# A change to a kernel

A Trainium2 kernel in Tile for eight cores. Each change is traced through the code before it is run; then its result is given, and at the end why.

## The inputs

From the reference program:

~~~python
kernel_name = 'mk_metaformer_d1_conv_nchw1024_568e23'
~~~

The reference program's inputs, by name, type and shape, before any split over the cores:

~~~text
x: bfloat16 [16, 1024, 12, 16]
L0_conv_cheb: bfloat16 [3, 1024, 1024]
L0_conv_W1: bfloat16 [12]
L0_conv_W2: bfloat16 [16, 12]
L0_conv_W3: bfloat16 [16]
L0_conv_bs: bfloat16 [1, 1024, 1024]
L0_conv_Vs: bfloat16 [1024, 1024]
L0_conv_U1: bfloat16 [1024]
L0_conv_U2: bfloat16 [16, 1024]
L0_conv_U3: bfloat16 [16]
L0_conv_be: bfloat16 [1, 12, 12]
L0_conv_Ve: bfloat16 [12, 12]
L0_conv_Theta: bfloat16 [3, 16, 16]
L0_ffn_W_base: bfloat16 [1024, 1024]
L0_ffn_b_base: bfloat16 [1024]
L0_ffn_gate_W: bfloat16 [10, 1024]
L0_ffn_gate_b: bfloat16 [10]
L0_ffn_lora_down: bfloat16 [10, 4, 1024]
L0_ffn_lora_up: bfloat16 [10, 1024, 4]
~~~

## The kernel

This version passes the check below. Lines that stand in the diff are not repeated here, as marked.

~~~python
from concourse import mybir
import concourse.bass as bass
from concourse.libnrt import PhysicalAddress
from concourse.masks import make_identity
from concourse.replica_groups import get_dma_mask_from_physical, logical_to_physical_core_id
ACT = mybir.ActivationFunctionType
OP = mybir.AluOpType
AX = mybir.AxisListType
ET = mybir.EngineType
BF = mybir.dt.bfloat16
F32 = mybir.dt.float32
PSUM = bass.MemoryType.PSUM
def input_shard_spec():
    return {"x": (("core_a", "core_b", "hbm"), None, None, None)}
def peer(arm, r):
    return logical_to_physical_core_id(arm.logical - arm.logical % 8 + r, arm.node_id_4)
def kernel(tc, ins, outs):
    nc = tc.nc
    x = ins["x"]
    full = lambda h: h[(slice(None),) * len(h.shape)]
    g = lambda n: full(ins["L0_conv_" + n])
    f = lambda n: full(ins["L0_ffn_" + n])
    out = outs[0]
    outv = out.rearrange("(r b) (p t) h w -> b p r (t h w)", b=2, t=8)
# ... lines 25 to 30 stand in the diff
        sm = es.enter_context(tc.tile_pool(name="sm", bufs=2))
        big = es.enter_context(tc.tile_pool(name="big", bufs=3, space=PSUM))
        acc = es.enter_context(tc.tile_pool(name="acc", bufs=2, space=PSUM))
# ... lines 34 to 39 stand in the diff
        gbr = cst.tile([1, 10], BF, name="gbr")
        bet = cst.tile([12, 12], BF, name="bet")
        ver = cst.tile([12, 12], BF, name="ver")
        bb = cst.tile([128, 8], BF, name="bb")
        sig = [reg.tile([128, 8, 1024], BF, name="sig%d" % b, offset=16384 * b) for b in range(2)]
        lupraw = reg.tile([106, 4096], BF, name="lupraw", offset=16384)
        glraw = reg.tile([50, 1024], BF, name="glraw", offset=24576)
        ust = reg.tile([17, 1024], BF, name="ust", offset=26624)
# ... lines 48 to 55 stand in the diff
        nc.gpsimd.dma_start(out=fst[:, 0:1], in_=g("U3").unsqueeze(1))
        nc.gpsimd.dma_start(out=fst[:, 1:2], in_=g("W3").unsqueeze(1))
        nc.sync.dma_start(out=w1r[:], in_=g("W1").unsqueeze(0))
# ... lines 59 to 176 stand in the diff
            nc.vector.tensor_reduce(em[:], ep[0:12, 0:12], axis=AX.X, op=OP.max, negate=True)
# ... lines 178 to 305 stand in the diff
            nc.vector.tensor_tensor(va[:], mb[:, 0:192], mb[:, 0:192], op=OP.mult)
# ... lines 307 to 329 stand in the diff
                nc.vector.tensor_scalar(n1[0:n], t8[0:n, 0:1], -1.0, None, op0=OP.mult)
                ex = sm.tile([128, 10], F32, name="ex")
                nc.scalar.activation(ex[0:n], lg[0:n], ACT.Exp, bias=n1[0:n], scale=1.0)
                mk = sm.tile([128, 10], F32, name="mk")
                nc.vector.tensor_scalar(mk[0:n], lg[0:n], t8[0:n, 1:2], None, op0=OP.is_ge)
                wu = sm.tile([128, 10], F32, name="wu")
                nc.vector.tensor_tensor(wu[0:n], ex[0:n], mk[0:n], op=OP.mult)
                ws = sm.tile([128, 1], F32, name="ws")
# ... lines 338 to 367 stand in the diff
                        dst = peer(arm, 0)
                        pa = PhysicalAddress.from_phys(dst, node_id=arm.node_id_4)
                        cc.remote_dma(land[:, arm.logical % 8 - 1], obf, remote_sem=cc.sems[0], pid=pa.pnc, routing_id=pa.rid, dma_engine_mask=get_dma_mask_from_physical(arm.pa.phys, dst))
                    else:
                        cc.wait_entry_barrier(synchronizes=[land[:]])
# ... lines 373 to 431 stand in the diff
~~~

## The check

Each version is built for the chip and then run in the instruction-level simulator with its race detector on. The run must end, and the outputs must be finite and agree with the reference within bounds. A version can fail by a data race, a semaphore race, a deadlock, NaN or inf, wrong values, a read of memory that it has not written, or a refusal by the build. The simulator fills memory that was never written with NaN and refuses most reads of bytes that still belong to an earlier tile. Tile gives a tile its slot at its first write; tiles of one tag take their slots in the order in which the code first writes them, while other ready work may be reordered; a deadlock over slots is found when the kernel is built.

## Change 1, to the kernel above

~~~diff
--- before.py
+++ after.py
@@ -25,6 +25,7 @@
     import contextlib
     es = contextlib.ExitStack()
     with es:
+        es.enter_context(tc.manual_schedule(engines={ET.PE, ET.DVE, ET.Activation, ET.Pool, ET.SP}))
         cst = es.enter_context(tc.tile_pool(name="cst", bufs=1))
         reg = es.enter_context(tc.tile_pool(name="reg", bufs=1))
         wk = es.enter_context(tc.tile_pool(name="wk", bufs=2))
@@ -34,6 +35,19 @@
         bigt = lambda: big.tile([128, 1024], F32, tag="big", name="bigt")
         trt = lambda: acc.tile([128, 1024], BF, tag="acc", name="trt")
         acct = lambda: acc.tile([128, 512], F32, tag="acc", name="acct")
+        idb = cst.tile([128, 128], BF, name="idb")
+        make_identity(nc, idb[:])
+        ones = cst.tile([128, 128], BF, name="ones")
+        nc.vector.memset(ones[:], 1.0)
+        nhalf = cst.tile([128, 1], F32, name="nhalf")
+        nc.vector.memset(nhalf[:], -0.5)
+        onesn = cst.tile([128, 128], BF, name="onesn")
+        nc.vector.memset(onesn[:], 1.0 / 1024.0)
+        dum = cst.tile([1, 2], F32, name="dum")
+        nc.vector.memset(dum[:], 0.0)
+        tsel = cst.tile([96, 2, 12], F32, name="tsel")
+        nc.vector.memset(tsel[:], 0.0)
+        nc.scalar.activation(dum[:, 0:1], dum[:, 0:1], ACT.Exp)
         xs = cst.tile([128, 2, 8, 192], BF, name="xs")
         fst = cst.tile([16, 62], BF, name="fst")
         w1r = cst.tile([1, 12], BF, name="w1r")
@@ -48,8 +62,8 @@
         vt = reg.tile([128, 8, 1024], BF, name="vt", offset=32768)
         cheb = cst.tile([128, 3, 8, 1024], BF, name="cheb")
         bst = cst.tile([128, 8, 1024], BF, name="bst", tag="bsw")
+        nc.scalar.dma_start(out=ust[1:17], in_=g("U2"))
         nc.sync.dma_start(out=xs[:, 0], in_=x[0].rearrange("(t p) a c -> p t (a c)", p=128))
-        nc.scalar.dma_start(out=ust[1:17], in_=g("U2"))
         nc.scalar.dma_start(out=ust[0:1], in_=g("U1").unsqueeze(0))
         nc.sync.dma_start(out=fst[:, 2:14], in_=g("W2"))
         nc.scalar.dma_start(out=fst[:, 14:62].rearrange("f (k o) -> f k o", k=3), in_=g("Theta").rearrange("k f o -> f k o"))
@@ -59,118 +73,137 @@
         nc.scalar.dma_start(out=bet[:], in_=g("be")[0])
         nc.sync.dma_start(out=ver[:], in_=g("Ve"))
         bsr = g("bs")[0].rearrange("(t p) m -> p t m", p=128)
-        for h in range(2):
+        def load_bs(h):
             nc.sync.dma_start(out=bst[:, :, 512 * h : 512 * h + 512], in_=bsr[:, :, 512 * h : 512 * h + 512])
+        load_bs(0)
         Vs = g("Vs")
         for t in range(8):
             nc.sync.dma_start_transpose(out=vt[:, t], in_=Vs[:, 128 * t : 128 * t + 128])
+        load_bs(1)
         chr_ = g("cheb").rearrange("k (t p) m -> p k t m", p=128)
         def load_cheb(q):
             for k in range(3):
                 nc.sync.dma_start(out=cheb[:, k, :, q * 256 : (q + 1) * 256], in_=chr_[:, k, :, q * 256 : (q + 1) * 256])
         load_cheb(0)
-        nc.sync.dma_start(out=xs[:, 1], in_=x[1].rearrange("(t p) a c -> p t (a c)", p=128))
-        for q in range(1, 4):
-            load_cheb(q)
         nc.gpsimd.dma_start(out=gbr[:], in_=f("gate_b").unsqueeze(0))
         nc.gpsimd.dma_start(out=bb[:], in_=f("b_base").rearrange("(p t) -> p t", t=8))
         nc.gpsimd.dma_start(out=glraw[0:10], in_=f("gate_W"))
         nc.gpsimd.dma_start(out=glraw[10:50], in_=f("lora_down").rearrange("e r d -> (e r) d"))
         for r in range(4):
             nc.gpsimd.dma_start(out=lupraw[32 * r : 32 * r + 10], in_=f("lora_up").rearrange("e o r -> e (o r)"))
-        idb = cst.tile([128, 128], BF, name="idb")
-        make_identity(nc, idb[:])
+        nc.sync.dma_start(out=xs[:, 1], in_=x[1].rearrange("(t p) a c -> p t (a c)", p=128))
+        for q in range(1, 4):
+            load_cheb(q)
+        xT = [cst.tile([97, 1024], BF, name="xT%d" % c) for c in range(2)]
+        nc.gpsimd.memset(xT[0][96:97], 1.0)
+        nc.gpsimd.memset(xT[1][96:97], 1.0)
+        pf = [cst.tile([96, 2, 3, 32], F32, name="pf%d" % c) for c in range(2)]
+        hw = [cst.tile([128, 4, 32], BF, name="hw%d" % c) for c in range(2)]
+        for c in range(2):
+            nc.gpsimd.memset(pf[c][:], 0.0)
+            nc.gpsimd.memset(hw[c][:], 0.0)
+        lupT = cst.tile([128, 1024], BF, name="lupT")
+        nc.gpsimd.memset(lupT[:], 0.0)
         idf = cst.tile([128, 128], F32, name="idf")
         nc.vector.tensor_copy(idf[:], idb[:])
-        ones = cst.tile([128, 128], BF, name="ones")
-        nc.vector.memset(ones[:], 1.0)
-        nhalf = cst.tile([128, 1], F32, name="nhalf")
-        nc.vector.memset(nhalf[:], -0.5)
-        onesn = cst.tile([128, 128], BF, name="onesn")
-        nc.vector.memset(onesn[:], 1.0 / 1024.0)
         a16 = cst.tile([128, 8], F32, name="a16")
         nc.vector.tensor_reduce(a16[:], idf[:].rearrange("p (a b) -> p a b", b=16), axis=AX.X, op=OP.add)
         fm = cst.tile([128, 16], F32, name="fm")
         nc.vector.tensor_reduce(fm[:], idf[:].rearrange("p (a b) -> p b a", b=16), axis=AX.X, op=OP.add)
-        tsel = cst.tile([96, 2, 12], F32, name="tsel")
-        nc.vector.memset(tsel[:], 0.0)
         for c in range(2):
             nc.vector.tensor_copy(tsel[:, c, 6 * c : 6 * c + 6], a16[0:96, 0:6])
         fmT = cst.tile([16, 6, 16], BF, name="fmT")
         nc.vector.tensor_copy(fmT[:], idb[0:16, 0:16].unsqueeze(1).to_broadcast([16, 6, 16]))
-        pst = acct()
-        nc.tensor.matmul(pst[0:96, 0:62], lhsT=fmT[:].rearrange("p a b -> p (a b)"), rhs=fst[:], start=True, stop=True)
-        nc.tensor.matmul(pst[0:128, 64:76], lhsT=ones[0:1, :], rhs=w1r[:], start=True, stop=True)
+        ut = cst.tile([128, 8, 17], BF, name="ut")
+        su = cst.tile([96, 17], F32, name="su")
         frep = cst.tile([96, 62], F32, name="frep")
-        nc.vector.tensor_copy(frep[:], pst[0:96, 0:62])
         w1b = cst.tile([96, 12], F32, name="w1b")
-        nc.vector.tensor_copy(w1b[:], pst[0:96, 64:76])
         u3s = cst.tile([96, 2, 12], F32, name="u3s")
-        nc.vector.tensor_scalar(u3s[:], tsel[:], frep[:, 0:1], None, op0=OP.mult)
-        vet_p = trt()
-        nc.tensor.transpose(vet_p[0:12, 0:12], ver[:], idb[0:12, 0:12])
         vet = cst.tile([12, 12], F32, name="vet")
-        nc.vector.tensor_copy(vet[:], vet_p[0:12, 0:12])
-        up = trt()
-        for t in range(8):
-            nc.tensor.transpose(up[:, t * 32 : t * 32 + 17], ust[:, 128 * t : 128 * t + 128], idb[0:17, 0:17])
-        ut = cst.tile([128, 8, 17], BF, name="ut")
-        nc.vector.tensor_copy(ut[:], up[:].rearrange("p (t c) -> p t c", c=32)[:, 0:8, 0:17])
-        sup = acct()
-        for t in range(8):
-            nc.tensor.matmul(sup[:, 0:17], lhsT=ones[:], rhs=ut[:, t], start=t == 0, stop=t == 7)
-        su = cst.tile([96, 17], F32, name="su")
-        nc.vector.tensor_copy(su[:], sup[0:96, 0:17])
-        lhsA = cst.tile([76, 1024], BF, name="lhsA")
-        rhsA = cst.tile([76, 1024], BF, name="rhsA")
-        nc.gpsimd.memset(lhsA[:], 0.0)
-        nc.gpsimd.memset(rhsA[:], 0.0)
+        def consts_a():
+            up = trt()
+            for t in range(8):
+                nc.tensor.transpose(up[:, t * 32 : t * 32 + 17], ust[:, 128 * t : 128 * t + 128], idb[0:17, 0:17])
+            nc.vector.tensor_copy(ut[:], up[:].rearrange("p (t c) -> p t c", c=32)[:, 0:8, 0:17])
+        def consts_b():
+            pst = acct()
+            nc.tensor.matmul(pst[0:96, 0:62], lhsT=fmT[:].rearrange("p a b -> p (a b)"), rhs=fst[:], start=True, stop=True)
+            nc.tensor.matmul(pst[0:128, 64:76], lhsT=ones[0:1, :], rhs=w1r[:], start=True, stop=True)
+            nc.vector.tensor_copy(frep[:], pst[0:96, 0:62])
+            nc.vector.tensor_copy(w1b[:], pst[0:96, 64:76])
+            nc.vector.tensor_scalar(u3s[:], tsel[:], frep[:, 0:1], None, op0=OP.mult)
+            vet_p = trt()
+            nc.tensor.transpose(vet_p[0:12, 0:12], ver[:], idb[0:12, 0:12])
+            nc.vector.tensor_copy(vet[:], vet_p[0:12, 0:12])
+            sup = acct()
+            for t in range(8):
+                nc.tensor.matmul(sup[:, 0:17], lhsT=ones[:], rhs=ut[:, t], start=t == 0, stop=t == 7)
+            nc.vector.tensor_copy(su[:], sup[0:96, 0:17])
+        lhsA = cst.tile([96, 1024], BF, name="lhsA")
+        rhsA = cst.tile([96, 1024], BF, name="rhsA")
+        Cs = [cst.tile([97, 576], BF, name="C%d" % c) for c in range(2)]
+        Y = [None, None]
         def front(b):
-            xT, mv, rs, nm = [], [], [], []
+            rs, nm = [], []
+            mv = sm.tile([96, 2, 2], F32, name="mv")
             for c in range(2):
                 xp = trt()
                 for t in range(8):
                     nc.tensor.transpose(xp[0:96, t * 128 : (t + 1) * 128], xs[:, b, t, 96 * c : 96 * c + 96], idb[:])
-                xc = cst.tile([97, 1024], BF, name="xT%d" % c, tag="xT%d" % c)
-                nc.scalar.copy(xc[0:96], xp[0:96])
-                nc.gpsimd.memset(xc[96:97], 1.0)
+                    if t == 3:
+                        yield
+                nc.scalar.copy(xT[c][0:96], xp[0:96])
                 st = sm.tile([96, 2, 6], F32, name="st")
                 nc.vector.bn_stats(st[:, 0], xp[0:96, 0:512])
                 nc.vector.bn_stats(st[:, 1], xp[0:96, 512:1024])
-                m = sm.tile([96, 2], F32, name="mv")
-                nc.vector.bn_aggr(m[:], st[:].rearrange("p a b -> p (a b)"))
-                r = sm.tile([96, 1], F32, name="rs")
-                nc.vector.tensor_scalar(r[:], m[:, 1:2], 1e-6, None, op0=OP.add)
-                nc.gpsimd.tensor_tensor(r[:], r[:], nhalf[0:96], op=OP.pow)
-                n = sm.tile([96, 1], F32, name="nm")
-                nc.vector.tensor_scalar(n[:], m[:, 0:1], -1.0, None, op0=OP.mult)
-                xT.append(xc), rs.append(r), nm.append(n)
+                nc.vector.bn_aggr(mv[:, c], st[:].rearrange("p a b -> p (a b)"))
+                yield
+            r2 = sm.tile([96, 2], F32, name="r2")
+            nc.vector.tensor_scalar(r2[:], mv[:, :, 1], 1e-6, None, op0=OP.add)
+            nc.gpsimd.tensor_tensor(r2[:], r2[:], nhalf[0:96].to_broadcast([96, 2]), op=OP.pow)
+            n2 = sm.tile([96, 2], F32, name="n2")
+            nc.vector.tensor_scalar(n2[:], mv[:, :, 0], -1.0, None, op0=OP.mult)
+            rs = [r2[:, c : c + 1] for c in range(2)]
+            nm = [n2[:, c : c + 1] for c in range(2)]
+            nb = sm.tile([96, 2], BF, name="nb")
+            nc.vector.tensor_copy(nb[:], n2[:])
+            if b == 0:
+                consts_b()
             gp = acct()
             for c in range(2):
                 for t in range(8):
                     nc.tensor.matmul(gp[0:96, 32 * c : 32 * c + 17], lhsT=xs[:, b, t, 96 * c : 96 * c + 96], rhs=ut[:, t], start=t == 0, stop=t == 7)
-            gl, da = [], []
-            for c in range(2):
-                gt = sm.tile([96, 17], F32, name="gt")
-                nc.vector.scalar_tensor_tensor(gt[:], su[:], nm[c][:], gp[0:96, 32 * c : 32 * c + 17], op0=OP.mult, op1=OP.add)
-                nc.vector.tensor_scalar(gt[:], gt[:], rs[c][:], None, op0=OP.mult)
+            yield
+            gt = sm.tile([96, 2, 17], F32, name="gt")
+            da = []
+            for c in range(2):
+                nc.vector.scalar_tensor_tensor(gt[:, c], su[:], nm[c], gp[0:96, 32 * c : 32 * c + 17], op0=OP.mult, op1=OP.add)
+            for c in range(2):
+                nc.vector.tensor_scalar(gt[:, c], gt[:, c], rs[c], None, op0=OP.mult)
                 d = sm.tile([96, 16], F32, name="da")
-                nc.vector.tensor_scalar(d[:], fm[0:96], gt[:, 0:1], None, op0=OP.mult)
-                gl.append(gt), da.append(d)
+                nc.vector.tensor_scalar(d[:], fm[0:96], gt[:, c, 0:1], None, op0=OP.mult)
+                da.append(d)
+            yield
+            yield
             hp = acct()
             for c in range(2):
                 nc.tensor.matmul(hp[0:16, 0:12], lhsT=da[c][:], rhs=tsel[:, c], start=c == 0, stop=c == 1)
             for c in range(2):
-                nc.tensor.matmul(hp[0:16, 16:28], lhsT=gl[c][:, 1:17], rhs=u3s[:, c], start=c == 0, stop=c == 1)
+                nc.tensor.matmul(hp[0:16, 16:28], lhsT=gt[:, c, 1:17], rhs=u3s[:, c], start=c == 0, stop=c == 1)
             ah = sm.tile([16, 28], F32, name="ah")
             nc.vector.tensor_copy(ah[:, 0:12], hp[0:16, 0:12])
             nc.vector.tensor_copy(ah[:, 16:28], hp[0:16, 16:28])
+            yield
+            yield
             pp = acct()
             nc.tensor.matmul(pp[0:12, 0:12], lhsT=ah[:, 0:12], rhs=ah[:, 16:28], start=True, stop=True)
             sg = sm.tile([12, 12], F32, name="sg")
             nc.vector.tensor_tensor(sg[:], pp[0:12, 0:12], bet[:], op=OP.add)
             nc.scalar.activation(sg[:], sg[:], ACT.Tanh, scale=0.5)
             nc.vector.tensor_scalar(sg[:], sg[:], 0.5, 0.5, op0=OP.mult, op1=OP.add)
+            yield
+            yield
+            yield
             ep = acct()
             nc.tensor.matmul(ep[0:12, 0:12], lhsT=sg[:], rhs=vet[:], start=True, stop=True)
             em = sm.tile([12, 1], F32, name="em")
@@ -178,128 +211,188 @@
             ee = sm.tile([12, 12], F32, name="ee")
             esum = sm.tile([12, 1], F32, name="esum")
             nc.scalar.activation(ee[:], ep[0:12, 0:12], ACT.Exp, bias=em[:], scale=1.0, accum_out=esum[:])
+            if b == 0:
+                nc.scalar.activation(dum[:, 1:2], dum[:, 1:2], ACT.Sigmoid)
             nc.vector.reciprocal(esum[:], esum[:])
             eb = sm.tile([12, 12, 16], F32, name="eb")
             nc.vector.tensor_scalar(eb[:], ee[:].unsqueeze(2).to_broadcast([12, 12, 16]), esum[:], None, op0=OP.mult)
+            yield
+            yield
+            yield
             rp = acct()
-            er, PLf, PLh, PLl = [], [], [], []
             for c in range(2):
                 nc.tensor.matmul(rp[0:96, 16 * c : 16 * c + 12], lhsT=eb[:, 6 * c : 6 * c + 6].rearrange("p a b -> p (a b)"), rhs=idf[0:12, 0:12], start=True, stop=True)
-            for c in range(2):
-                e = sm.tile([96, 12], F32, name="er")
-                nc.vector.tensor_scalar(e[:], rp[0:96, 16 * c : 16 * c + 12], rs[c][:], None, op0=OP.mult)
-                ew = sm.tile([96, 12], F32, name="ew")
-                ewr = sm.tile([96, 1], F32, name="ewr")
-                nc.vector.tensor_tensor(ew[:], e[:], w1b[:], op=OP.mult)
-                nc.vector.tensor_reduce(ewr[:], ew[:], axis=AX.X, op=OP.add)
-                pf = sm.tile([96, 4, 32], F32, name="pf")
-                nc.gpsimd.memset(pf[:], 0.0)
-                nc.vector.tensor_scalar(pf[:, 0:2, 0:12], frep[:, 2:14].unsqueeze(1).to_broadcast([96, 2, 12]), ewr[:], None, op0=OP.mult)
-                nc.vector.tensor_scalar(pf[:, 2:4, 0:12], e[:].unsqueeze(1).to_broadcast([96, 2, 12]), frep[:, 1:2], None, op0=OP.mult)
-                ph = sm.tile([96, 128], BF, name="ph")
-                pf2 = pf[:].rearrange("p a b -> p (a b)")
-                nc.vector.tensor_copy(ph[:], pf2)
-                pl = sm.tile([96, 128], BF, name="pl")
-                nc.vector.tensor_tensor(pl[:], pf2, ph[:], op=OP.subtract)
-                er.append(e), PLf.append(pf2), PLh.append(ph), PLl.append(pl)
-            bp = acct()
-            for c in range(2):
-                nc.tensor.matmul(bp[:, 0:1], lhsT=PLf[c], rhs=nm[c][:], start=c == 0, stop=c == 1)
-            bl = sm.tile([128, 1], F32, name="bl")
-            nc.vector.tensor_copy(bl[:], bp[:, 0:1])
-            lp = bigt()
-            for h in range(2):
-                hs = slice(h * 512, (h + 1) * 512)
-                i = 0
-                for c in range(2):
-                    for P in (PLh, PLl):
-                        nc.tensor.matmul(lp[:, hs], lhsT=P[c][:], rhs=xT[c][0:96, hs], start=i == 0, stop=i == 3)
-                        i += 1
-            nc.scalar.activation(lhsA[0:44], lp[0:44], ACT.Identity, bias=bl[0:44], scale=1.0)
-            rtmp = wk.tile([128, 1024], BF, name="rtmp", tag="eT")
-            nc.scalar.activation(rhsA[0:44], lp[64:108], ACT.Identity, bias=bl[64:108], scale=1.0)
-            nc.scalar.activation(rtmp[64:76], lp[64:76], ACT.Identity, bias=bl[64:76], scale=1.0)
-            nc.vector.tensor_copy(lhsA[64:76], lhsA[0:12])
-            nc.vector.scalar_tensor_tensor(lhsA[32:44], lp[32:44], bl[32:44], lhsA[32:44], op0=OP.add, op1=OP.subtract)
-            nc.vector.scalar_tensor_tensor(rhsA[64:76], lp[64:76], bl[64:76], rtmp[64:76], op0=OP.add, op1=OP.subtract)
-            return xT, er, nm
-        def makeC(xT, er, nm):
-            C = []
-            for c in range(2):
-                cc = cst.tile([97, 576], BF, name="C%d" % c, tag="C%d" % c)
+            er = sm.tile([96, 2, 12], F32, name="er")
+            ew = sm.tile([96, 2, 12], F32, name="ew")
+            ewr = sm.tile([96, 2], F32, name="ewr")
+            for c in range(2):
+                nc.vector.tensor_scalar(er[:, c], rp[0:96, 16 * c : 16 * c + 12], rs[c], None, op0=OP.mult)
+            nc.vector.tensor_tensor(ew[:], er[:], w1b[:].unsqueeze(1).to_broadcast([96, 2, 12]), op=OP.mult)
+            nc.vector.tensor_reduce(ewr[:], ew[:], axis=AX.X, op=OP.add)
+            ph, pl = [], []
+            for c in range(2):
+                nc.vector.tensor_scalar(pf[c][:, 0, :, 0:12], frep[:, 2:14].unsqueeze(1).to_broadcast([96, 3, 12]), ewr[:, c : c + 1], None, op0=OP.mult)
+                nc.vector.tensor_scalar(pf[c][:, 1, :, 0:12], er[:, c].unsqueeze(1).to_broadcast([96, 3, 12]), frep[:, 1:2], None, op0=OP.mult)
+                h_ = sm.tile([96, 2, 96], BF, name="ph")
+                l_ = sm.tile([96, 2, 96], BF, name="pl")
+                pfv = pf[c][:].rearrange("p a r k -> p a (r k)")
+                nc.vector.tensor_copy(h_[:], pfv)
+                nc.vector.tensor_tensor(l_[:], pfv, h_[:], op=OP.subtract)
+                ph.append(h_), pl.append(l_)
+            for c in range(2):
                 for k in range(3):
                     nc.gpsimd.tensor_tensor(
-                        cc[0:96, 192 * k : 192 * (k + 1)].rearrange("p (u o) -> p u o", o=16),
-                        er[c][:].unsqueeze(2).to_broadcast([96, 12, 16]),
+                        Cs[c][0:96, 192 * k : 192 * (k + 1)].rearrange("p (u o) -> p u o", o=16),
+                        er[:, c].unsqueeze(2).to_broadcast([96, 12, 16]),
                         frep[:, 14 + 16 * k : 30 + 16 * k].unsqueeze(1).to_broadcast([96, 12, 16]),
                         op=OP.mult,
                     )
-                C.append(cc)
-            nb = sm.tile([96, 2], BF, name="nb")
-            for c in range(2):
-                nc.vector.tensor_copy(nb[:, c : c + 1], nm[c][:])
+            for _ in range(6 * b):
+                yield
+            bp = acct()
+            for a in range(2):
+                for c in range(2):
+                    nc.tensor.matmul(bp[0:96, a : a + 1], lhsT=pf[c][:, a].rearrange("p r k -> p (r k)"), rhs=nm[c], start=c == 0, stop=c == 1)
+            bl = sm.tile([96, 2], F32, name="bl")
+            nc.vector.tensor_copy(bl[:], bp[0:96, 0:2])
+            for h in range(2):
+                hs = slice(h * 512, (h + 1) * 512)
+                lp = bigt()
+                for a in range(2):
+                    for c in range(2):
+                        for P in (ph, pl):
+                            nc.tensor.matmul(lp[0:96, 512 * a : 512 * a + 512], lhsT=P[c][:, a], rhs=xT[c][0:96, hs], start=(c == 0 and P is ph), stop=(c == 1 and P is pl))
+                            yield
+                L, R = lp[:, 0:512], lp[:, 512:1024]
+                nc.scalar.activation(lhsA[:, hs], L[0:96], ACT.Identity, bias=bl[:, 0:1], scale=1.0)
+                nc.scalar.activation(rhsA[:, hs], R[0:96], ACT.Identity, bias=bl[:, 1:2], scale=1.0)
+                nc.vector.scalar_tensor_tensor(lhsA[32:44, hs], L[32:44], bl[32:44, 0:1], lhsA[32:44, hs], op0=OP.add, op1=OP.subtract)
+                nc.vector.scalar_tensor_tensor(rhsA[64:76, hs], R[64:76], bl[64:76, 1:2], rhsA[64:76, hs], op0=OP.add, op1=OP.subtract)
+                if b == 0:
+                    yield
             for h in range(2):
                 bp2 = acct()
                 for c in range(2):
-                    nc.tensor.matmul(bp2[96:97, 0:288], lhsT=nb[:, c : c + 1], rhs=C[c][0:96, 288 * h : 288 * h + 288], start=c == 0, stop=c == 1, tile_position=(0, 96))
-                nc.vector.tensor_copy(C[1][96:97, 288 * h : 288 * h + 288], bp2[96:97, 0:288])
-            return C
-        def yproj(xT, C):
-            y = cst.tile([128, 8, 3, 192], BF, name="ysb", tag="ysb")
+                    nc.tensor.matmul(bp2[96:97, 0:288], lhsT=nb[:, c : c + 1], rhs=Cs[c][0:96, 288 * h : 288 * h + 288], start=c == 0, stop=c == 1, tile_position=(0, 96))
+                yield
+                nc.vector.tensor_copy(Cs[1][96:97, 288 * h : 288 * h + 288], bp2[96:97, 0:288])
+        def yproj(b):
+            y = Y[b] = cst.tile([128, 8, 3, 192], BF, name="ysb%d" % b, tag="ysb")
             for t in range(8):
-                yp = bigt()
+                yv = y[:, t].rearrange("p k a -> p (k a)")
                 for h in range(2):
+                    yp = acct()
                     ns = slice(288 * h, 288 * h + 288)
                     ts = slice(128 * t, 128 * t + 128)
-                    nc.tensor.matmul(yp[:, 512 * h : 512 * h + 288], lhsT=xT[0][0:96, ts], rhs=C[0][0:96, ns], start=True, stop=False)
-                    nc.tensor.matmul(yp[:, 512 * h : 512 * h + 288], lhsT=xT[1][0:97, ts], rhs=C[1][0:97, ns], start=False, stop=True)
-                nc.scalar.copy(y[:, t].rearrange("p k a -> p (k a)").rearrange("p (h n) -> p h n", h=2), yp[:].rearrange("p (h n) -> p h n", h=2)[:, :, 0:288])
-            return y
+                    nc.tensor.matmul(yp[:, 0:288], lhsT=xT[0][0:96, ts], rhs=Cs[0][0:96, ns], start=True, stop=False)
+                    nc.tensor.matmul(yp[:, 0:288], lhsT=xT[1][0:97, ts], rhs=Cs[1][0:97, ns], start=False, stop=True)
+                    nc.scalar.copy(yv[:, ns], yp[:, 0:288])
+                    if b == 0 or h:
+                        yield
+        def prods0():
+            for t in range(0, 8, 2):
+                zp = bigt()
+                for u in range(2):
+                    us = slice(512 * u, 512 * u + 512)
+                    nc.tensor.matmul(zp[:, us], lhsT=idb[:], rhs=bst[:, t + u, 0:512], start=True, stop=False)
+                    nc.tensor.matmul(zp[:, us], lhsT=lhsA[0:76, 128 * (t + u) : 128 * (t + u) + 128], rhs=rhsA[0:76, 0:512], start=False, stop=True)
+                nc.scalar.activation(sig[0][:, t : t + 2, 0:512], zp[:].rearrange("p (u n) -> p u n", u=2), ACT.Sigmoid)
+                yield
         def prods(b, h):
             hs = slice(h * 512, (h + 1) * 512)
             for t in range(0, 8, 2):
                 zp = bigt()
                 for u in range(2):
-                    nc.tensor.matmul(zp[:, 512 * u : 512 * u + 512], lhsT=lhsA[:, 128 * (t + u) : 128 * (t + u) + 128], rhs=rhsA[:, hs], start=True, stop=True)
-                nc.vector.tensor_tensor(sig[b][:, t : t + 2, hs], zp[:].rearrange("p (u n) -> p u n", u=2), bst[:, t : t + 2, hs], op=OP.add)
-            for t in range(0, 8, 4):
-                nc.scalar.activation(sig[b][:, t : t + 4, hs], sig[b][:, t : t + 4, hs], ACT.Sigmoid)
-        def stile(b, s):
+                    nc.tensor.matmul(zp[:, 512 * u : 512 * u + 512], lhsT=lhsA[0:76, 128 * (t + u) : 128 * (t + u) + 128], rhs=rhsA[0:76, hs], start=True, stop=True)
+                    yield
+                sv = sig[b][:, t : t + 2, hs]
+                nc.vector.tensor_tensor(sv, zp[:].rearrange("p (u n) -> p u n", u=2), bst[:, t : t + 2, hs], op=OP.add)
+                if b == 0:
+                    nc.scalar.activation(sv, sv, ACT.Sigmoid)
+                    if t == 6:
+                        nc.scalar.activation(dum[:, 0:1], dum[:, 0:1], ACT.Exp)
+                else:
+                    yield
+        def sigs(b, h):
+            sv = sig[b][:, :, 512 * h : 512 * h + 512]
+            nc.scalar.activation(sv[:, 0:4], sv[:, 0:4], ACT.Sigmoid)
+            nc.scalar.activation(sv[:, 4:8], sv[:, 4:8], ACT.Sigmoid)
+            nc.scalar.activation(dum[:, 0:1], dum[:, 0:1], ACT.Exp)
+            yield
+        ED, MR = {}, {}
+        def S(i):
+            b, s = divmod(i, 8)
             sp = bigt()
             vs = slice(128 * s, 128 * s + 128)
             for t in range(8):
                 for h in range(2):
                     hs = slice(h * 512, (h + 1) * 512)
                     nc.tensor.matmul(sp[:, hs], lhsT=sig[b][:, t, vs], rhs=vt[:, t, hs], start=t == 0, stop=t == 7)
+                yield
             nmx = sm.tile([128, 1], F32, name="nmx")
             nc.vector.tensor_reduce(nmx[:], sp[:], axis=AX.X, op=OP.max, negate=True)
             eT = wk.tile([128, 1024], BF, name="eT")
-            den = sm.tile([128, 1], F32, name="den", bufs=3)
+            den = sm.tile([128, 1], F32, name="den", bufs=4)
             nc.scalar.activation(eT[:], sp[:], ACT.Exp, bias=nmx[:], scale=1.0, accum_out=den[:])
+            E = wk.tile([128, 8, 128], BF, name="E")
+            nc.sync.dma_start_transpose(out=E[:], in_=eT[:])
+            ED[i] = E, den
+        def Mk(i):
+            E, den = ED.pop(i)
+            s = i % 8
+            M = wk.tile([128, 3, 8, 128], BF, name="M", bufs=3)
+            vs = slice(128 * s, 128 * s + 128)
+            nc.gpsimd.tensor_tensor(M[:, 2], E[:], cheb[:, 2, :, vs], op=OP.mult)
             rd = sm.tile([128, 1], F32, name="rd", bufs=4)
             nc.vector.reciprocal(rd[:], den[:])
-            E = wk.tile([128, 8, 128], BF, name="E")
-            nc.sync.dma_start_transpose(out=E[:], in_=eT[:])
-            M = wk.tile([128, 3, 8, 128], BF, name="M", bufs=3)
-            for k in range(3):
+            for k in range(2):
                 nc.vector.tensor_tensor(M[:, k], E[:], cheb[:, k, :, vs], op=OP.mult)
-            return M, rd
-        def ctile(b, s, M, rd, y, xx, x1A):
+            MR[i] = M, rd
+        xx = [wk.tile([128, 8, 2, 192], BF, name="xx%d" % b, bufs=1) for b in range(2)]
+        x1A = [wk.tile([128, 8, 192], BF, name="x1A%d" % b, bufs=1) for b in range(2)]
+        def conv(i):
+            b, s = divmod(i, 8)
+            M, rd = MR.pop(i)
             cp = acct()
-            i = 0
+            n = 0
             for k in range(3):
                 for t in range(8):
-                    nc.tensor.matmul(cp[:, 0:192], lhsT=M[:, k, t], rhs=y[:, t, k], start=i == 0, stop=i == 23)
-                    i += 1
+                    nc.tensor.matmul(cp[:, 0:192], lhsT=M[:, k, t], rhs=Y[b][:, t, k], start=n == 0, stop=n == 23)
+                    n += 1
+                    if n % 5 == 0:
+                        yield
             cr = sm.tile([128, 192], F32, name="cr")
             nc.scalar.activation(cr[:], cp[:, 0:192], ACT.Relu, scale=rd[:])
-            nc.vector.tensor_tensor(xx[:, s, 0], cr[:], xs[:, b, s], op=OP.add)
-            nc.scalar.activation(xx[:, s, 1], xx[:, s, 0], ACT.Square)
-            nc.sync.dma_start(out=x1A[16 * s : 16 * s + 16], in_=xx[:, s, 0])
-        def ffn_a(xx):
+            nc.vector.tensor_tensor(xx[b][:, s, 0], cr[:], xs[:, b, s], op=OP.add)
+            nc.scalar.activation(xx[b][:, s, 1], xx[b][:, s, 0], ACT.Square)
+            nc.sync.dma_start(out=x1A[b][16 * s : 16 * s + 16], in_=xx[b][:, s, 0])
+        glt = cst.tile([128, 8, 50], BF, name="glt")
+        gbb = cst.tile([128, 10], F32, name="gbb")
+        bbf = cst.tile([128, 8], F32, name="bbf")
+        def gates():
+            glp = trt()
+            for s in range(8):
+                nc.tensor.transpose(glp[:, s * 64 : s * 64 + 50], glraw[:, 128 * s : 128 * s + 128], idb[0:50, 0:50])
+            gbp = acct()
+            nc.tensor.matmul(gbp[:, 0:10], lhsT=ones[0:1, :], rhs=gbr[:], start=True, stop=True)
+            yield
+            nc.vector.tensor_copy(glt[:], glp[:].rearrange("p (s c) -> p s c", c=64)[:, 0:8, 0:50])
+            nc.vector.tensor_copy(gbb[:], gbp[:, 0:10])
+            nc.vector.tensor_copy(bbf[:], bb[:])
+            for r in range(4):
+                nc.gpsimd.tensor_copy(lupT[32 * r : 32 * r + 10], lupraw[32 * r : 32 * r + 10].rearrange("e (o r) -> e o r", r=4)[:, :, r])
+                yield
+        wt = cst.tile([128, 8, 1024], BF, name="wt", tag="bsw")
+        def wload():
+            for t in range(8):
+                nc.sync.dma_start_transpose(out=wt[:, t], in_=f("W_base")[:, 128 * t : 128 * t + 128])
+            yield
+        def ffn(b):
             mq = acct()
             for s in range(8):
-                nc.tensor.matmul(mq[:, 0:384], lhsT=onesn[:], rhs=xx[:, s].rearrange("p a b -> p (a b)"), start=s == 0, stop=s == 7)
+                nc.tensor.matmul(mq[:, 0:384], lhsT=onesn[:], rhs=xx[b][:, s].rearrange("p a b -> p (a b)"), start=s == 0, stop=s == 7)
+                if s % 3 == 2:
+                    yield
             mb = sm.tile([128, 384], F32, name="mb", bufs=1)
             nc.vector.tensor_copy(mb[:], mq[:, 0:384])
             va = sm.tile([128, 192], F32, name="va", bufs=1)
@@ -307,23 +400,29 @@
             nc.vector.tensor_tensor(va[:], mb[:, 192:384], va[:], op=OP.subtract)
             nc.vector.tensor_scalar(va[:], va[:], 0.0, 1e-5, op0=OP.max, op1=OP.add)
             nc.scalar.activation(va[:], va[:], ACT.Sqrt)
-            nc.vector.reciprocal(va[:], va[:])
+            nc.scalar.activation(dum[:, 0:1], dum[:, 0:1], ACT.Exp)
             mbb = sm.tile([128, 2, 192], BF, name="mbb", bufs=1)
             nc.vector.tensor_copy(mbb[:, 0], mb[:, 0:192])
+            xn = wk.tile([128, 8, 192], BF, name="xn", bufs=1)
+            nc.vector.tensor_tensor(xn[:], xx[b][:, :, 0], mbb[:, 0].unsqueeze(1).to_broadcast([128, 8, 192]), op=OP.subtract)
+            for _ in range(6):
+                yield
+            nc.vector.reciprocal(va[:], va[:])
             nc.vector.tensor_copy(mbb[:, 1], va[:])
-            xn = wk.tile([128, 8, 192], BF, name="xn", bufs=1)
             for s in range(0, 8, 4):
-                nc.vector.tensor_tensor(xn[:, s : s + 4], xx[:, s : s + 4, 0], mbb[:, 0].unsqueeze(1).to_broadcast([128, 4, 192]), op=OP.subtract)
                 nc.vector.tensor_tensor(xn[:, s : s + 4], xn[:, s : s + 4], mbb[:, 1].unsqueeze(1).to_broadcast([128, 4, 192]), op=OP.mult)
-            return xn
-        def ffn_g(xn):
-            hT = sm.tile([128, 192], BF, name="hT", bufs=1)
-            for (o, n) in ((0, 128), (128, 64)):
+            for _ in range(5):
+                yield
+            hT = sm.tile([128, 192], BF, name="hT", bufs=2)
+            lgs, gps = [], []
+            for c, (o, n) in enumerate(((0, 128), (128, 64))):
                 gp = acct()
                 for s in range(8):
                     nc.tensor.matmul(gp[0:n, 0:50], lhsT=xn[:, s, o : o + n], rhs=glt[:, s], start=s == 0, stop=s == 7)
+                ga = sm.tile([128, 50], F32, name="ga")
+                nc.vector.tensor_copy(ga[0:n], gp[0:n, 0:50])
                 lg = sm.tile([128, 10], F32, name="lg")
-                nc.vector.tensor_tensor(lg[0:n], gp[0:n, 0:10], gbb[0:n], op=OP.add)
+                nc.vector.tensor_tensor(lg[0:n], ga[0:n, 0:10], gbb[0:n], op=OP.add)
                 t8 = sm.tile([128, 8], F32, name="t8")
                 nc.vector.max(t8[0:n], lg[0:n])
                 n1 = sm.tile([128, 1], F32, name="n1")
@@ -338,30 +437,55 @@
                 nc.vector.tensor_reduce(ws[0:n], wu[0:n], axis=AX.X, op=OP.add)
                 nc.vector.reciprocal(ws[0:n], ws[0:n])
                 nc.vector.tensor_scalar(wu[0:n], wu[0:n], ws[0:n], 0.25, op0=OP.mult, op1=OP.mult)
-                hw = sm.tile([128, 4, 32], BF, name="hw")
-                nc.gpsimd.memset(hw[:], 0.0)
                 nc.vector.tensor_tensor(
-                    hw[0:n, :, 0:10].rearrange("p r e -> p e r"),
-                    gp[0:n, 10:50].rearrange("p (e r) -> p e r", r=4),
+                    hw[c][0:n, :, 0:10].rearrange("p r e -> p e r"),
+                    ga[0:n, 10:50].rearrange("p (e r) -> p e r", r=4),
                     wu[0:n].unsqueeze(2).to_broadcast([n, 10, 4]),
                     op=OP.mult,
                 )
-                hp = trt()
-                nc.tensor.transpose(hp[:, 0:n], hw[0:n].rearrange("p r e -> p (r e)"), idb[0:n, 0:n])
-                nc.scalar.copy(hT[:, o : o + n], hp[:, 0:n])
-            return hT
-        def ffn_o(b, xn, hT, x1A):
-            ob = wk.tile([128, 8, 192], BF, name="ob")
-            for to in range(8):
-                fp = acct()
+                yield
+            ob = wk.tile([128, 8, 192], BF, name="ob", bufs=1) if b == 0 else reg.tile([128, 8, 192], BF, name="ob1", offset=43008)
+            def base(to, fp):
                 for s in range(8):
                     nc.tensor.matmul(fp[:, 0:192], lhsT=wt[:, s, to::8], rhs=xn[:, s], start=s == 0, stop=False)
+                    if s % 4 == 3:
+                        yield
+            def fin(to, fp):
                 nc.tensor.matmul(fp[:, 0:192], lhsT=lupT[:, to::8], rhs=hT[:], start=False, stop=True)
-                nc.vector.scalar_tensor_tensor(ob[:, to], fp[:, 0:192], bbf[:, to : to + 1], x1A[:, to], op0=OP.add, op1=OP.add)
-            return ob
-        def ship(b, ob):
+                nc.vector.scalar_tensor_tensor(ob[:, to], fp[:, 0:192], bbf[:, to : to + 1], x1A[b][:, to], op0=OP.add, op1=OP.add)
+            def trans():
+                for c, (o, n) in enumerate(((0, 128), (128, 64))):
+                    hp = trt()
+                    nc.tensor.transpose(hp[:, 0:n], hw[c][0:n].rearrange("p r e -> p (r e)"), idb[0:n, 0:n])
+                    nc.vector.tensor_copy(hT[:, o : o + n], hp[:, 0:n])
+            if b == 0:
+                for _ in range(10):
+                    yield
+                trans()
+                for _ in range(3):
+                    yield
+                for to in range(8):
+                    fp = acct()
+                    yield from base(to, fp)
+                    fin(to, fp)
+            else:
+                fps = [bigt() for _ in range(3)]
+                fpl = [fps[to // 2][:, 512 * (to % 2) : 512 * (to % 2) + 192] for to in range(6)]
+                for to in range(6):
+                    yield from base(to, fpl[to])
+                trans()
+                for to in range(6):
+                    fin(to, fpl[to])
+                for to in range(6, 8):
+                    fp = acct()
+                    yield from base(to, fp)
+                    fin(to, fp)
+            OB[b] = ob
+        OB = {}
+        def ship(b):
             land = reg.tile([128, 7, 1536], BF, name="land%d" % b, offset=21504 * b)
-            obf = ob[:].rearrange("p t a -> p (t a)")
+            obf = OB[b][:].rearrange("p t a -> p (t a)")
+            nc.sync.dma_start(out=outv[b][:, 0], in_=obf)
             with tc.collective(replica_groups=[list(range(8))], shared_outs=[land[:]], sems=1, stream="s%d" % b) as cc:
                 for arm in tc.SwitchCoreId([ET.Pool, ET.SP], n=128):
                     if arm.logical % 8:
@@ -373,59 +497,47 @@
                         tot = sum(bin(get_dma_mask_from_physical(peer(arm, r), arm.pa.phys)).count("1") for r in range(1, 8))
                         cc.wait_inc(cc.sems[0], tot, acquire=[land[:]])
                         nc.sync.dma_start(out=outv[b][:, 1:8], in_=land[:])
-            nc.sync.dma_start(out=outv[b][:, 0], in_=obf)
-        fr0 = front(0)
-        prods(0, 0)
-        C0 = makeC(*fr0)
-        St = {}
-        St[0, 0] = stile(0, 0)
-        prods(0, 1)
-        glp = trt()
-        for s in range(8):
-            nc.tensor.transpose(glp[:, s * 64 : s * 64 + 50], glraw[:, 128 * s : 128 * s + 128], idb[0:50, 0:50])
-        glt = cst.tile([128, 8, 50], BF, name="glt")
-        nc.vector.tensor_copy(glt[:], glp[:].rearrange("p (s c) -> p s c", c=64)[:, 0:8, 0:50])
-        lupT = cst.tile([128, 1024], BF, name="lupT")
-        nc.gpsimd.memset(lupT[:], 0.0)
-        for r in range(4):
-            nc.gpsimd.tensor_copy(lupT[32 * r : 32 * r + 10], lupraw[32 * r : 32 * r + 10].rearrange("e (o r) -> e o r", r=4)[:, :, r])
-        gbp = acct()
-        nc.tensor.matmul(gbp[:, 0:10], lhsT=ones[0:1, :], rhs=gbr[:], start=True, stop=True)
-        gbb = cst.tile([128, 10], F32, name="gbb")
-        nc.vector.tensor_copy(gbb[:], gbp[:, 0:10])
-        bbf = cst.tile([128, 8], F32, name="bbf")
-        nc.vector.tensor_copy(bbf[:], bb[:])
-        xx = [wk.tile([128, 8, 2, 192], BF, name="xx%d" % b, bufs=1) for b in range(2)]
-        x1A = [wk.tile([128, 8, 192], BF, name="x1A%d" % b, bufs=1) for b in range(2)]
-        St[0, 1] = stile(0, 1)
-        y = yproj(fr0[0], C0)
-        for s in range(8):
-            if s + 2 < 8:
-                St[0, s + 2] = stile(0, s + 2)
-            else:
-                St[1, s - 6] = stile(1, s - 6)
-            ctile(0, s, *St.pop((0, s)), y, xx[0], x1A[0])
-            if s == 1:
-                fr1 = front(1)
-                C1 = makeC(*fr1)
-            if s == 3:
-                prods(1, 0)
-                prods(1, 1)
-                wt = cst.tile([128, 8, 1024], BF, name="wt", tag="bsw")
-                for t in range(8):
-                    nc.sync.dma_start_transpose(out=wt[:, t], in_=f("W_base")[:, 128 * t : 128 * t + 128])
-        y = yproj(fr1[0], C1)
-        for s in range(8):
-            if s + 2 < 8:
-                St[1, s + 2] = stile(1, s + 2)
-            ctile(1, s, *St.pop((1, s)), y, xx[1], x1A[1])
-            if s == 3:
-                xn0 = ffn_a(xx[0])
-                hT0 = ffn_g(xn0)
-            if s == 5:
-                ob0 = ffn_o(0, xn0, hT0, x1A[0])
-        ship(0, ob0)
-        xn1 = ffn_a(xx[1])
-        hT1 = ffn_g(xn1)
-        ob1 = ffn_o(1, xn1, hT1, x1A[1])
-        ship(1, ob1)
+        sides = []
+        def drain(n=None):
+            while sides if n is None else len(sides) > n:
+                try:
+                    next(sides[0])
+                except StopIteration:
+                    sides.pop(0)
+        def step():
+            while sides:
+                try:
+                    next(sides[0])
+                    return
+                except StopIteration:
+                    sides.pop(0)
+        def run(gen):
+            for _ in gen:
+                step()
+        consts_a()
+        sides += [front(0), prods0()]
+        drain()
+        sides += [prods(0, 1), yproj(0), gates()]
+        run(S(0))
+        run(S(1))
+        drain(1)
+        Mk(0)
+        sides += [front(1), prods(1, 0), prods(1, 1), sigs(1, 0), sigs(1, 1), wload()]
+        for i in range(16):
+            if i == 6:
+                drain()
+            if i == 8:
+                sides += [yproj(1), ffn(0)]
+            if i + 2 < 16:
+                run(S(i + 2))
+            if i + 1 < 16:
+                Mk(i + 1)
+            if i == 8:
+                drain(1)
+            if i == 15:
+                drain()
+            run(conv(i))
+        ship(0)
+        sides.append(ffn(1))
+        drain()
+        ship(1)
~~~

### Trace

**1. Diff, in order.**
- `tc.manual_schedule(...)`: five engines named.
- Constants moved up; new `dum` [1,2] F32, memset 0, then an in-place Exp on `dum[:, 0:1]`.
- DMA order: `ust` first, `load_bs(0)`, `vt`, `load_bs(1)`, then `cheb`; `xs[:, 1]` later.
- `xT`, `pf`, `hw`, `lupT` become persistent `cst` tiles, memset by GpSimd.
- `consts_a`/`consts_b` wrap `up`, `pst`, `vet_p`, `sup` (tag `acc`).
- `lhsA`/`rhsA` grow to 96 rows; `front`, `yproj`, `prods`, `ffn` become generators; `prods0` and `sigs` are new.
- `S`/`Mk`/`conv` replace `stile`/`ctile`; `gates` and `wload` are new.
- `ob1` sits at `reg` offset 43008; `ship` writes its own slice first.
- Driver: `sides`, `drain`, `step`, `run`.

**2. Space.** Is there a new overflow? Against the passing version: `ob` goes from two buffers to one (-3072 B). `pf` goes from 2×512 to 2×768 (+512). `ph` and `pl` go from 256 to 384, two buffers each (+512). `hT` adds 384, `ga` 2×224=448, `gt` 128, `er`/`ew` 128, and `dum` and `den` 32 each. `hw` moves at equal size. The net is about -900 B. `ob1` ends at 43008+3072=46080, inside the 49152 that `vt` already reaches. PSUM is 3×4 KiB + 2×2 KiB = 16 KiB.

**3. `reg` overlaps.** `sig1` covers 16384..32768, over `lupraw`, `glraw` and `ust`. `ust` is last read in `consts_a()`. `glraw` and `lupraw` are read in `gates()`, which precedes `front(1), prods(1, 0)` in `sides`, and `step` advances only `sides[0]`. `land0` (0..21504), `land1` (21504..43008) and `ob1` are first used after the loop that holds S(15), the last reader of `sig1` and `vt`.

**4. Tag `acc`, two slots.** Can a side generator hold two while `conv` holds `cp`? Only `gates` holds two (`glp`, `gbp`) over a yield. S(0) and S(1) give 16 steps: 8 for `prods(0, 1)`, 8 for `yproj(0)`. `drain(1)` finishes `yproj(0)` and leaves `gates`. At i=0, S(2) gives 8 steps; the second reads both tiles, before `conv(0)` writes `cp`. In `front(1)`, `xp`, `gp`, `hp`, `pp`, `ep`, `rp`, `bp`, `bp2` each have their reader emitted before the next tile's first write. In `ffn(0)`, `mq`, `gp`, `hp`, `fp` are held singly. At most one side tile plus `cp`.

**5. Tag `big`, three slots.** S holds `sp`; a side holds one `lp` or `zp`. `ffn(1)` takes three after every S has been read, and then uses only `acc` tiles. No cycle.

**6. Ring tags.** At i=0, S(2) writes E(2): E(0) was consumed by `Mk(0)`, E(1) remains, so two slots suffice. At i=6, E(7) and E(8) are live; at i=13, E(14) and E(15). `M` holds i and i+1 of three slots. `ysb`: Y[1]'s first write comes at i=8, after conv(7), Y[0]'s last reader. `bsw`: `wload` follows `prods(1, 1)`, the last reader of `bst`.

**7. Are new reads covered?** `lhsA[:, hs]` and `rhsA[:, hs]` write all 96 rows for h=0 and 1; readers use 0:76. The `pf` gaps are memset, giving zero rows. L replicas become hi, lo, hi and R replicas hi, hi, lo through the two `subtract` lines at 32:44 and 64:76, so the product keeps hi·hi + lo·hi + hi·lo. `xT[1][96:97]` is memset once and `scalar.copy` touches 0:96 only. `Cs[1][96:97]` comes from `bp2`. `hw` gaps are memset.

**8. Order of front data.** `drain()` at i==6 completes `front(1)`, `prods(1, *)` and `sigs` before S(8) reads `sig[1]`. `front(1)` overwrites `xT`, `Cs` and `lhsA` after `prods(0, 1)` and `yproj(0)` were emitted. `drain(1)` at i==8 completes Y[1] before conv(8).

**9. PSUM accumulation.** The Trainium skill (PSUM) states that `first_mm` clears bits over the whole bank for the written quadrants. In `ffn(1)` six groups stay open: `fps[to // 2][:, 512 * (to % 2) ...]` gives each its own 2 KiB bank. In `gp`, c=0 stops before c=1 starts. `prods0` opens one group per bank and closes it with the `lhsA` matmul. No partial sum is lost.

**10. Operand legality.** `gt[:, c]` takes `su` from SBUF and `gp` from PSUM, one PSUM input. `Mk`'s GpSimd product and the `lupT` copies use SBUF only. `hw[c]` now reads `ga` in SBUF, start partition 0 like `wu`. The DVE inputs at 32:44 and 64:76 start at one partition each.

**11. `dum`.** These warm-up activations write in place: does the value stay bounded? `dum[:, 0:1]` is memset only once, to 0.0. `nc.scalar.activation(dum[:, 0:1], dum[:, 0:1], ACT.Exp)` runs at these points:
- start: exp(0) = 1;
- `prods(0, 1)`, t == 6: exp(1) = 2.718;
- `sigs(1, 0)`: exp(2.718) = 15.15;
- `sigs(1, 1)`: exp(15.15) ≈ 3.8e6;
- `ffn(0)`, after the Sqrt: exp(3.8e6), far above the roughly 88.7 where fp32 exp overflows, gives +inf;
- `ffn(1)`: exp(+inf) = +inf.

The Trainium skill's ScalarE page says +Inf gives +Inf for exp, so the sixth call does not recover. `dum` is F32, so nothing saturates it. The Sigmoid touches `dum[:, 1:2]`, the other element. No line resets column 0 between calls. The input-to-output chain on one tile fixes the sequence on every schedule. Nothing reads `dum` except the next call, so the infinity does not spread to `out`; it is a non-finite value produced on the way.

**12. `ship`.** The `ob0` store and `remote_dma` read `OB[0]` after `ffn(0)`, which is done by i==15. `ffn(1)` issues nothing on GpSimd or the SP queue, so core 0's waits there do not feed back into its own compute. Part of the arm is left out.

**13. Weighing.** Slots, overlaps, coverage and accumulation all close. The remaining fault is step 11: data-independent and certain on every core and schedule, inf at the `ffn(0)` Exp. A check that looked only at the output tensors would not meet it, which leaves some chance of passing. The forecast is that inf is reported on the way.

Verdict before the run: it produces NaN or inf (chance of passing: 27 in 100).

### Result

The version produced NaN or inf.

~~~text
concourse.bass_interp.WorkerFailure: Worker process crashed during simulation: 1 (exit code 1), 2 (exit code 1), 3 (exit code 1), 4 (exit code 1), 5 (exit code 1), 6 (exit code 1), 7 (exit code 1), 8 (exit code 1)
Worker 1 raised bass_rust.NonfiniteError: dt.float32@dum_125_set:[[2, 1], [1, 1]]_acted has 1 nonfinite elements, 100%
(The other workers' errors are in this exception's `raised`, and on stderr.)
~~~

## Trying a fix

Step 11 found this fault. Worker 1's message names `dum` (`dum_125_set`), float32 with 1 nonfinite element: the `ACT.Exp` chain on `dum[:, 0:1]`, which overflows at the fifth call, in `ffn(0)`. All eight workers crash because the chain uses no input data. The warm-ups need a bounded argument.

~~~diff
--- before.py
+++ after.py
@@ -48,5 +48,5 @@
         tsel = cst.tile([96, 2, 12], F32, name="tsel")
         nc.vector.memset(tsel[:], 0.0)
-        nc.scalar.activation(dum[:, 0:1], dum[:, 0:1], ACT.Exp)
+        nc.scalar.activation(dum[:, 0:1], dum[:, 0:1], ACT.Exp, scale=-1.0)
         xs = cst.tile([128, 2, 8, 192], BF, name="xs")
         fst = cst.tile([16, 62], BF, name="fst")
@@ -311,5 +311,5 @@
                     nc.scalar.activation(sv, sv, ACT.Sigmoid)
                     if t == 6:
-                        nc.scalar.activation(dum[:, 0:1], dum[:, 0:1], ACT.Exp)
+                        nc.scalar.activation(dum[:, 0:1], dum[:, 0:1], ACT.Exp, scale=-1.0)
                 else:
                     yield
@@ -318,5 +318,5 @@
             nc.scalar.activation(sv[:, 0:4], sv[:, 0:4], ACT.Sigmoid)
             nc.scalar.activation(sv[:, 4:8], sv[:, 4:8], ACT.Sigmoid)
-            nc.scalar.activation(dum[:, 0:1], dum[:, 0:1], ACT.Exp)
+            nc.scalar.activation(dum[:, 0:1], dum[:, 0:1], ACT.Exp, scale=-1.0)
             yield
         ED, MR = {}, {}
@@ -401,5 +401,5 @@
             nc.vector.tensor_scalar(va[:], va[:], 0.0, 1e-5, op0=OP.max, op1=OP.add)
             nc.scalar.activation(va[:], va[:], ACT.Sqrt)
-            nc.scalar.activation(dum[:, 0:1], dum[:, 0:1], ACT.Exp)
+            nc.scalar.activation(dum[:, 0:1], dum[:, 0:1], ACT.Exp, scale=-1.0)
             mbb = sm.tile([128, 2, 192], BF, name="mbb", bufs=1)
             nc.vector.tensor_copy(mbb[:, 0], mb[:, 0:192])
~~~

With `scale=-1.0` the six calls give about 1, 0.368, 0.692, 0.500, 0.606 and 0.545; any non-negative input yields at most 1, so overflow is impossible. Operands, order, slots and space stay the same, and nothing else reads `dum`. The main risk is a second fault after the old stopping point: late `conv` steps, `ffn(1)`, or the transfers in `ship`. The trace found none there, so passing is likely. Chance of passing: 85 in 100.

The patched version passed the check.

The patched version passed, so bounding the warm-up argument was enough; it was not run on a chip. The patch cures the growth and keeps the six Exp calls, their places and their order, giving up nothing. The pass bears out no single call's value, nor each of the four edits alone. The forecast's "nothing else reads `dum`" is too wide: the `ACT.Sigmoid` line reads `dum[:, 1:2]`, once, from 0. Reading a constant such as `nhalf[0:1]` would also do.

## Why change 1 failed

The rule that decides the case comes from the message: the checker rejects a nonfinite activation result, even one on which no output depends. The message does not say which call produced it; the fifth follows from the arithmetic. Before the change the kernel had no `dum` and no warm-up call.

On a chip (not run), no output should depend on the infinity; only the checker is shown to object.

The trace in hindsight. The trace's forecast was right, and step 11 decided it. The run settles the doubt in step 13: a nonfinite activation result in a scratch tile is itself reported, without reaching an output. The patched version's pass agrees that no second fault was hidden behind it. Step 1 lists `lupT` among tiles that become persistent, but it was already a `cst` tile memset by GpSimd. Step 12 is wrong that part of the arm is left out: the lines between the diff's hunks are printed with the kernel.

To carry over. When a change adds dummy activations to prime tables, check that each reads an element no dummy call writes, or that the repeated map stays bounded; an in-place Exp repeated five times from 0 overflows fp32, and this checker rejects the inf though no output uses it.
